# A change to a kernel

A Trainium2 kernel in raw Bass. Each change is traced through the code before it is run; then its result is given, and at the end why.

## The inputs

From the reference program:

~~~python
kernel_name = 'mk_pixart_seq_d4_seqx_r8_919e9a'
~~~

The reference program's inputs, by name, type and shape:

~~~text
x: float32 [8, 256, 128]
cond_1024: float32 [8, 128]
ctx_768: float32 [8, 1601, 96]
L0_xcond_ln1_w: float32 [128]
L0_xcond_ln1_b: float32 [128]
L0_xcond_g1_w: float32 [128, 128]
L0_xcond_g1_b: float32 [128]
L0_xcond_b1_w: float32 [128, 128]
L0_xcond_b1_b: float32 [128]
L0_xcond_ln2_w: float32 [128]
L0_xcond_ln2_b: float32 [128]
L0_xcond_g2_w: float32 [128, 128]
L0_xcond_g2_b: float32 [128]
L0_xcond_b2_w: float32 [128, 128]
L0_xcond_b2_b: float32 [128]
L0_xcond_sa_wq: float32 [128, 1024]
L0_xcond_sa_wkv: float32 [128, 2048]
L0_xcond_sa_wo: float32 [1024, 128]
L0_xcond_sa_bo: float32 [128]
L0_xcond_ca_lnc_w: float32 [96]
L0_xcond_ca_lnc_b: float32 [96]
L0_xcond_ca_wq: float32 [128, 1024]
L0_xcond_ca_wkv: float32 [96, 2048]
L0_xcond_ca_wo: float32 [1024, 128]
L0_xcond_ca_bo: float32 [128]
L0_xcond_ff_w1: float32 [128, 512]
L0_xcond_ff_b1: float32 [512]
L0_xcond_ff_w2: float32 [512, 128]
L0_xcond_ff_b2: float32 [128]
L1_xcond_W_ada: float32 [128, 768]
L1_xcond_b_ada: float32 [768]
L1_xcond_W_qkv: float32 [128, 384]
L1_xcond_b_qkv: float32 [384]
L1_xcond_W_proj: float32 [128, 128]
L1_xcond_b_proj: float32 [128]
L1_xcond_W_ctx: float32 [96, 128]
L1_xcond_b_ctx: float32 [128]
L1_xcond_W_q: float32 [128, 128]
L1_xcond_W_k: float32 [128, 128]
L1_xcond_W_v: float32 [128, 128]
L1_xcond_W_out: float32 [128, 128]
L1_xcond_b_out: float32 [128]
L1_xcond_W_fc1: float32 [128, 512]
L1_xcond_b_fc1: float32 [512]
L1_xcond_W_fc2: float32 [512, 128]
L1_xcond_b_fc2: float32 [128]
L2_xcond_n1_w: float32 [128, 256]
L2_xcond_n1_b: float32 [256]
L2_xcond_n2_w: float32 [128, 256]
L2_xcond_n2_b: float32 [256]
L2_xcond_n3_w: float32 [128, 256]
L2_xcond_n3_b: float32 [256]
L2_xcond_q1: float32 [128, 1024]
L2_xcond_k1: float32 [128, 1024]
L2_xcond_v1: float32 [128, 1024]
L2_xcond_o1_w: float32 [1024, 128]
L2_xcond_o1_b: float32 [128]
L2_xcond_q2: float32 [128, 1024]
L2_xcond_k2: float32 [96, 1024]
L2_xcond_v2: float32 [96, 1024]
L2_xcond_o2_w: float32 [1024, 128]
L2_xcond_o2_b: float32 [128]
L2_xcond_ff_w1: float32 [128, 1024]
L2_xcond_ff_b1: float32 [1024]
L2_xcond_ff_w2: float32 [512, 128]
L2_xcond_ff_b2: float32 [128]
L3_xcond_adaln_w: float32 [1152, 128]
L3_xcond_adaln_b: float32 [1152]
L3_xcond_qn_w: float32 [8]
L3_xcond_qn_b: float32 [8]
L3_xcond_kn_w: float32 [8]
L3_xcond_kn_b: float32 [8]
L3_xcond_ca_in_w: float32 [384, 128]
L3_xcond_ca_in_b: float32 [384]
L3_xcond_ca_out_w: float32 [128, 128]
L3_xcond_ca_out_b: float32 [128]
L3_xcond_cond_w: float32 [128, 96]
L3_xcond_cond_b: float32 [128]
L3_xcond_w1: float32 [512, 128]
L3_xcond_w3: float32 [512, 128]
L3_xcond_w2: float32 [128, 512]
~~~

## The kernel

This version passes the check below. Parts that the changes do not touch are left out, as marked.

~~~python
from contextlib import ExitStack
import concourse.bass as bass
from concourse import mybir
F32 = mybir.dt.float32
BF16 = mybir.dt.bfloat16
F16 = mybir.dt.float16
ALU = mybir.AluOpType
ACT = mybir.ActivationFunctionType
AX = mybir.AxisListType
P = 128
B, N, D = 8, 256, 128
M, DC = 1601, 96
H = 16
QT = N // P
CT = -(-M // P)
LAST = M - (CT - 1) * P
MP = CT * P
FF = 4
BANK = 512
EPS0, EPS1 = 1e-5, 1e-6
class Attention:
    def __init__(self, sub, wide, cross, rope=False, src=None, vbias=False):
        self.sub, self.wide, self.cross, self.rope = sub, wide, cross, rope
        self.src, self.vbias = src, vbias
        self.heads = 2 if wide else 4
        self.units = 2 * (H // self.heads)
        self.keys = M if cross else N
        self.kt = -(-self.keys // P)
        self.scale = float((64 if wide else 8) ** -0.5)
        self.dk = DC if (cross and wide) else D
        self.kc = [(a, min(BANK, self.keys - a)) for a in range(0, self.keys, BANK)]
        jobs = []
# ... lines 33 to 40 left out
        if cross:
            jobs += vals
            for h in range(self.heads):
                for q in range(QT):
                    jobs += [("max", (h, q), k) for k in range(len(self.kc))]
        else:
            jobs += [("max", (h, None), 0) for h in range(self.heads)] + vals
        self.jobs = jobs
        kinds = [kind for kind, _, _ in jobs]
        self.last_max = len(kinds) - 1 - kinds[::-1].index("max")
        self.last_val = len(kinds) - 1 - kinds[::-1].index("val")
        self.span = {k: range(kinds.index(k), kinds.index(k) + kinds.count(k)) for k in ("op", "val", "max")}
        full = [t for t in range(self.kt) if (t + 1) * P <= self.keys]
        rest = [t for t in range(self.kt) if (t + 1) * P > self.keys]
        if wide:
            self.chunks = [[[(h, i), (h, i + 1)] for h in range(2)] for i in full[::2]]
            self.chunks += [[[(0, t), (1, t)]] for t in rest]
        else:
            self.chunks = [[[(0, t), (1, t)], [(2, t), (3, t)]] for t in range(self.kt)]
        self.weigh = []
        for banks in self.chunks:
            blocks = [(h, k, 2 * i + m) for i, bank in enumerate(banks) for m, (h, k) in enumerate(bank)]
            tiles = sorted({k for _, k, _ in blocks})
            self.weigh.append([[one for one in blocks if one[1] == k] for k in tiles])
        C = len(self.chunks)
        self.head = min(2, C)
        self.steps = []
        for c in range(C):
            if c + self.head < C:
                self.steps += [("scores", c + self.head, i) for i in range(len(self.chunks[c + self.head]))]
            self.steps += [("values", c, i) for i in range(len(self.weigh[c]))]
        if self.head > 1:
            self.steps = []
            for c in range(2, C + 2):
                if c - 2 < C:
                    self.steps += [("values", c - 2, i) for i in range(len(self.weigh[c - 2]))]
                if c < C:
                    self.steps += [("scores", c, i) for i in range(len(self.chunks[c]))]
    def cost(self, kind, i, k):
        if kind == "val":
            return BANK
        if kind == "max":
            return self.kc[k][1] if self.cross else BANK
        w = (2 * N if self.wide else N) if i == 0 else self.kc[i - 1][1]
        if self.rope:
            return 4 * w if k else w
        return 2 * w
    def last_unit(self, u):
        n = self.units - 2 + u
        return n // 4, n % 4
    def rows(self, t):
        return min(P, self.keys - t * P)
    def sum_steps(self, c):
        return sum(1 if i == 0 or len(banks) == 1 else 2 for i, banks in enumerate(self.chunks[:c]))
    def slot_uses(self, r):
        return len(self.jobs[r::2])
WIDE = {0: Attention(0, True, False, rope=True), 1: Attention(1, True, True, rope=True),
        6: Attention(6, True, False), 7: Attention(7, True, True)}
NARROW = {3: Attention(3, False, False, vbias=True), 4: Attention(4, False, True, src=0),
          9: Attention(9, False, False), 10: Attention(10, False, True, src=1, vbias=True)}
ATT = {**WIDE, **NARROW}
FFN = {2: 0, 5: 1, 8: 2, 11: 3}
END = 12
NARROW_AT = {s: i for i, s in enumerate(NARROW)}
ATTS = [ATT[s] for s in sorted(ATT)]
def prelude(s):
    out = []
    if s == 1:
        out += [("ctx", s, j) for j in range(8)] + [("gate", s, 0)]
    if s in ATT and ATT[s].src is not None:
        out += [("src", s, j) for j in range(len(ATT[s].kc))]
    if s - 1 in FFN:
# ... lines 113 to 119 left out
LATENCY = {"ctx": 700, "gate": 700, "src": 500, "ln": 5000, "ff": 1200, "ffout": 1500, "hn": 4000}
def spread_over(t, costs):
    steps = len(t.steps)
    n = max(1, steps - 1)
    total, at, due = sum(c for c, _ in costs), 0, []
    for c, wait in costs:
        due.append(at + wait)
        at += c
    cuts = [sum(d < total * i / n for d in due) for i in range(1, n)]
    return cuts + [len(costs)] * (steps - n + 1)
SQ, SK, SV, SQS, SKS, SO = 0, 256, 384, 512, 768, 896
STAGE = SO + P
NQ, NK, NO, NV = 0, 4 * P, 8 * P, 12 * P
NCOLS = 12 * P + 4 * 32
N_MOD = 27
C_MODB = 0
C_LNW = C_MODB + N_MOD
C_LNB = C_LNW + 12
C_CLNW = C_LNB + 12
C_CLNB = C_CLNW + 1
C_SRCB = C_CLNB + 1
C_FFB = C_SRCB + 2
C_QB = C_FFB + 4 * 8
C_KB = C_QB + 16
C_NEGK = C_KB + 16
C_NEGQ = C_NEGK + 1
C_HEAD = C_NEGQ + 1
C_COND = C_HEAD + 4
C_END = C_COND + B
R_OUT = 0
R_VB = 12 * P
R_END = R_VB + 4 * P
K_ID, K_SEL = 0, P
K_END = 2 * P
# ... lines 154 to 170 left out
    def pre(self, b, s, u, c):
        return b * self.total + (self.base["pre", s, u] + c + self.credit)
    def at(self, b, t, g, c=0):
        i, v = g
        ph = ("att", t.sub)
        inc = self.inc[ph]
        fixed = self.base[ph] + v * inc + c + self.credit
        if not isinstance(i, int):
            return b * self.total + i * (4 * inc) + (fixed + self.gap[ph])
        return b * self.total + (fixed + 4 * i * inc + (self.gap[ph] if (i, v) != (0, 0) else 0))
def build(nc, a):
    with ExitStack() as ctx:
        def sb(name, shape, dt=F32):
            return ctx.enter_context(nc.sbuf_tensor(name, shape, dt))
        def psum(name, shape):
            return ctx.enter_context(nc.psum_tensor(name, shape, F32))
        def sem(name):
            return ctx.enter_context(nc.semaphore(name))
# ... lines 189 to 254 left out
        scores = psum("scores", [P, 2, 2 * BANK])
# ... lines 256 to 260 left out
        N_MOD_FIRST = 2 * CT
# ... lines 262 to 264 left out
        mod_scale = ff_g_flat[:, 0:12 * B].rearrange("p (m b) -> p m b", b=B)
        def units(per):
            def of(p):
                return per(ATT[p[1]]) if p[0] == "att" else 0
            return of
        def steps(kind, n=1, step=None):
            def of(p):
                if p[0] == "att":
                    return 0
                return n * sum(k == kind and step in (None, j) for k, _, j in prelude(p[1]))
            return of
        def ring_jobs(r):
            def of(p):
                if p[0] == "att":
                    return ATT[p[1]].slot_uses(r)
                return len(prelude(p[1])[r::2])
            return of
        def pass_end(n):
            return lambda p: n if p == ("pre", END, 1) else 0
        def count(name, of, credit=0):
            return Count(sem(name), of, credit)
        job_full = count("job_full", lambda p: sum(ring_jobs(r)(p) for r in range(2)))
        slot_free = [count(f"slot_free{r}", ring_jobs(r), 1) for r in range(2)]
        op_ready = count("op_ready", units(lambda t: t.ops), 1)
        rope_sum = count("rope_sum", units(lambda t: t.ops if t.rope else 0), 1)
        rope_high = count("rope_high", units(lambda t: t.ops if t.rope else 0))
        q_split = count("q_split", units(lambda t: 0 if t.wide else 1))
        max_ready = count("max_ready", units(lambda t: 1))
        shift_ready = count("shift_ready", units(lambda t: 1))
        scores_full = count("scores_full", units(lambda t: len(t.chunks)))
        exp_done = count("exp_done", units(lambda t: len(t.chunks)), 2)
        av_done = count("av_done", units(lambda t: len(t.chunks)), 2)
        o_copied = count("o_copied", units(lambda t: 0 if t.wide else 1))
        sums_spread = count("sums_spread", units(lambda t: 0 if t.wide else 1))
        inv_ready = count("inv_ready", units(lambda t: 1))
        attn_ready = count("attn_ready", units(lambda t: 1), 1)
        weight_step = count("weight_step", units(lambda t: t.sum_steps(len(t.chunks)) if t.wide else 0), 2)
        wide_sums = count("wide_sums", units(lambda t: 1 if t.wide else 0), 1)
        wide_projected = count("wide_projected", units(lambda t: 1 if t.wide else 0), 3)
        stage_used = count("stage_used", units(lambda t: 1 if t.wide else 0), 3)
        narrow_projected = count("narrow_projected", units(lambda t: 0 if t.wide else 1))
        stage_in = [count(f"stage_in{w}", units(lambda t: 4 if t.wide else 0)) for w in range(2)]
        wo_in = [count(f"wo_in{w}", units(lambda t: 4 if t.wide else 0)) for w in range(2)]
        x_in_done = count("x_in_done", pass_end(32))
        ctx_in_done = count("ctx_in_done", pass_end(64))
        x_done = count("x_done", lambda p: int(p[0] == "pre"))
        y_gated = count("y_gated", lambda p: {10: 1, END: 1}.get(p[1], 0) if p[0] == "pre" else 0)
        x_out_ready = count("x_out_ready", lambda p: int(p[:2] == ("pre", END)), 2)
        x_out_sent = count("x_out_sent", lambda p: 16 * (p[:2] == ("pre", END)))
        x_out_free = count("x_out_free", lambda p: int(p[:2] == ("pre", END)), 2)
        ab_ready = count("ab_ready", lambda p: int(p == ("pre", 0, 0)))
        ctx_stat = count("ctx_stat", steps("ctx", 1, 0))
        ctx_mv_ready = count("ctx_mv_ready", steps("ctx", 1, 0))
        ctx_var_ready = count("ctx_var_ready", steps("ctx", 1, 0))
        ctx_rstd_ready = count("ctx_rstd_ready", steps("ctx", 1, 0))
        ctx_norm_ready = count("ctx_norm_ready", steps("ctx", 1, 0))
        stat = count("stat", steps("ln"))
        mv_ready = count("mv_ready", steps("ln"))
        var_ready = count("var_ready", steps("ln"))
        rstd_ready = count("rstd_ready", steps("ln"))
        xn_ready = count("xn_ready", steps("ln"))
        diag_ready = count("diag_ready", steps("gate"))
        hn_step = count("hn_step", steps("hn", 5, 0))
        hn_rstd_ready = count("hn_rstd_ready", steps("hn", 2, 0))
        const_in = sem("const_in")
        init_done = sem("init_done")
        cond_ready = sem("cond_ready")
        mod_full = sem("mod_full")
        mod_step = sem("mod_step")
        waited_sp, waited_dve = sem("waited_sp"), sem("waited_dve")
        N_CONST = 10
        block = ctx.enter_context(nc.Block())
        def unit(t, n):
            return (n // 4, n % 4) if n < t.units else None
        def is_first(g):
            return isinstance(g[0], int) and tuple(g) == (0, 0)
        def pre_items(s, u):
            return [("pre", s, u, m) for m in range(len(prelude(s)))]
        def job_items(t, g, kinds=("op", "val", "max")):
            return [("job", t, g, j) for j, (kind, _, _) in enumerate(t.jobs) if kind in kinds]
        def plan(t, g, n1, n2, nxt):
            steps = len(t.steps)
            if n1 is None or is_first(g):
                if n1 is None:
                    items = pre_items(nxt.sub if nxt else END, 0) + (job_items(nxt, (0, 0)) if nxt else [])
                else:
                    items = pre_items(t.sub, 1) + job_items(t, n1)
                    if not t.cross:
                        items += job_items(t, n2, ("op",))
                cuts = [0] * (steps - 1) + [len(items)]
            else:
                items = job_items(t, n1) if t.cross else job_items(t, n1, ("val",))
                if not t.cross and n2 is not None:
                    items += job_items(t, n2, ("op",))
                cuts = [-(-len(items) * (n + 2) // (steps + 1)) for n in range(steps)]
            before = 0
            if t.cross:
                cuts = spread_over(t, [item_cost(one) for one in items])
            elif cuts[0] > 0 and not is_first(g) and n1 is not None:
                before = -(-len(items) // (steps + 1))
            cuts = [0, before] + cuts
            return [items[a0:a1] for a0, a1 in zip(cuts, cuts[1:])]
        def item_cost(one):
            if one[0] == "pre":
                kind = prelude(one[1])[one[3]][0]
                return LATENCY[kind], LATENCY[kind] if kind in ("ln", "hn", "ffout") else 0
            t, j = one[1], one[3]
            return t.cost(*t.jobs[j]), 0
        def prepared(t, g, n1, nxt):
            if n1 is not None:
                return t, n1
            return (nxt, (0, 0)) if nxt else None
        def uses(eng, t, nxt, one):
            def peeled(n):
                one(t, unit(t, n), unit(t, n + 1), unit(t, n + 2), nxt)
            if not t.wide:
                for n in range(t.units):
                    peeled(n)
                return
            peeled(0)
            with eng.Fori(0, t.units // 4 - 1) as i:
                def at(v):
                    return (i, v) if v < 4 else (i + 1, v - 4)
                for v in range(1, 5):
                    one(t, at(v), at(v + 1), at(v + 2), nxt)
            for n in range(t.units - 3, t.units):
                peeled(n)
        def whole_pass(eng, item, start, one):
            for it in pre_items(0, 0) + job_items(ATTS[0], (0, 0)):
                item(it)
            start(ATTS[0], (0, 0))
            for n, t in enumerate(ATTS):
                uses(eng, t, ATTS[n + 1] if n + 1 < len(ATTS) else None, one)
            for it in pre_items(END, 1):
                item(it)
        def maxima_ahead(t, n2):
            return job_items(t, n2, ("max",)) if not t.cross and n2 is not None else []
        def keys_from(t, u):
            if not t.cross:
                return (n_t if t.sub == 9 else h_t)[:, u, :]
            if t.src is not None or t.sub == 1:
                return src_t[:, u, :]
            return ctx_t[:, u, :]
        def norms_before(s, m):
            return sum(kind == "ln" for kind, _, _ in prelude(s)[:m])
        def attention_before(s):
            return ATTS[-1] if s == END else ATTS[[t.sub for t in ATTS].index(s) - 1]
        def projected(t):
            return wide_projected if t.wide else narrow_projected
        @block.sync
        def _(sp):
# ... lines 416 to 428 left out
            def load(b):
                full = (CT - 1) * P
                for u in range(2):
                    sp.dma_start(x_in[:, u, :, :], tokens[b, u, :, :, :]).then_inc(x_in_done.sem, 16)
                for u in range(2):
                    sp.dma_start(ctx_in[:, u, 0:CT - 1, :], context[b, u, 0:full, :].rearrange("(t p) d -> p t d", p=P))\
                        .then_inc(ctx_in_done.sem, 16)
                    sp.dma_start(ctx_in[0:LAST, u, CT - 1, :], context[b, u, full:M, :]).then_inc(ctx_in_done.sem, 16)
            def weights(b, t):
                w = SO if t.rope else SQS
                blob = a[f"wide{t.sub}"]
                def one(i, slot):
                    sp.wait_ge(stage_used.sem, stage_used.at(b, t, (i, 2 * slot), -2))
                    sp.sem_inc(waited_sp, 1)
                    sp.dma_start(stage[:, slot, 0:w], blob[i * 2 + slot, :, 0:w]).then_inc(stage_in[slot].sem, 16)
                    sp.wait_ge(wide_projected.sem, wide_projected.at(b, t, (i, 2 * slot), -2))
                    sp.sem_inc(waited_sp, 1)
                    sp.dma_start(wo_stage[:, slot, :], blob[i * 2 + slot, :, w:w + P]).then_inc(wo_in[slot].sem, 16)
                one(0, 0)
                one(0, 1)
                with sp.Fori(1, t.units // 4) as i:
                    one(i, 0)
                    one(i, 1)
# ... lines 452 to 470 left out
        def _(pool):
# ... lines 472 to 480 left out
            def program(b):
                def item(one):
                    if one[0] != "pre":
                        return
                    _, sp, u, m = one
                    kind, s, j = prelude(sp)[m]
                    if kind == "ctx" and j == 0:
                        pool.wait_ge(ctx_mv_ready.sem, ctx_mv_ready.pre(b, sp, u, 1))
                        pool.tensor_tensor(ctx_var[:, :], ctx_mv[:, :, 1], eps0[:, 0:CT], ALU.add)\
                            .then_inc(ctx_var_ready.sem, 1)
                        pool.wait_ge(ctx_var_ready.sem, ctx_var_ready.pre(b, sp, u, 1))
                        pool.tensor_tensor(ctx_rstd[:, :], ctx_var[:, :], minus_half[:, 0:CT], ALU.pow)\
                            .then_inc(ctx_rstd_ready.sem, 1)
                    elif kind == "ln":
                        n = norms_before(sp, m) + 1
                        eps = eps0 if s // 3 in (0, 2) else eps1
                        pool.wait_ge(mv_ready.sem, mv_ready.pre(b, sp, u, n))
                        pool.tensor_tensor(var[:, :], mv[:, :, 1], eps[:, 0:QT], ALU.add).then_inc(var_ready.sem, 1)
                        pool.wait_ge(var_ready.sem, var_ready.pre(b, sp, u, n))
                        pool.tensor_tensor(rstd[:, :], var[:, :], minus_half[:, 0:QT], ALU.pow).then_inc(rstd_ready.sem, 1)
                    elif kind == "hn" and j == 0:
                        pool.wait_ge(hn_step.sem, hn_step.pre(b, sp, u, 4))
                        pool.tensor_tensor(hn_var[:, :], hn_var[:, :], eps1[:, :], ALU.add)\
                            .then_inc(hn_rstd_ready.sem, 1)
                        pool.wait_ge(hn_rstd_ready.sem, hn_rstd_ready.pre(b, sp, u, 1))
                        pool.tensor_tensor(hn_rstd[:, :], hn_var[:, :], minus_half[:, 0:32], ALU.pow)\
                            .then_inc(hn_rstd_ready.sem, 1)
                def add_weights(t, g, c):
                    s = chunk_slot(t, g, c)
                    n = t.rows(t.chunks[c][0][0][1])
                    total = weight_sum[0:n, :, :]
                    block = probs[0:n, s, :].rearrange("p (h m n) -> p h m n", h=2, m=2)
                    pool.wait_ge(exp_done.sem, exp_done.at(b, t, g, c + 1))
                    if c == 0:
                        pool.wait_ge(wide_sums.sem, wide_sums.at(b, t, g, 0))
                        pool.tensor_tensor(total, block[:, :, 0, :], block[:, :, 1, :], ALU.add)\
                            .then_inc(weight_step.sem, 1)
                        return
                    if len(t.chunks[c]) == 1:
                        adds = [probs[0:n, s, 0:BANK].rearrange("p (h n) -> p h n", h=2)]
                    else:
                        adds = [block[:, :, m, :] for m in range(2)]
                    for m, one in enumerate(adds):
                        pool.wait_ge(weight_step.sem, weight_step.at(b, t, g, t.sum_steps(c) + m))
                        pool.tensor_tensor(total, total, one, ALU.add).then_inc(weight_step.sem, 1)
                def use(t, g, n1, n2, nxt):
                    if t.wide:
                        for c in range(t.head):
                            add_weights(t, g, c)
                    todo = plan(t, g, n1, n2, nxt)
                    for one in todo[0]:
                        item(one)
                    for (kind, c, i), items in zip(t.steps, todo[1:]):
                        if t.wide and kind == "scores" and i == len(t.chunks[c]) - 1:
                            add_weights(t, g, c)
                        for one in items:
                            item(one)
                whole_pass(pool, item, lambda t, g: None, use)
            with pool.Fori(0, B // 2) as b:
                program(b)
        @block.tensor
        def _(pe):
            def mm(out, lhs, rhs, start, stop):
                return pe.matmul(out, lhs, rhs, start=start, stop=stop, skip_group_check=True)
# ... lines 545 to 549 left out
            for m in range(N_MOD):
                silu = 6 <= m < 12 or m >= 18
                w = mod_w[:, m, :] if m < N_MOD_FIRST else mod_w_rest[:, m - N_MOD_FIRST, :]
                last = mm(scores[:, 0, m * B:(m + 1) * B], w,
                          cond_silu if silu else cols[:, C_COND:C_COND + B], True, True)
            last.then_inc(mod_full, 1)
            pe.wait_ge(init_done, 2)
            def program(b):
                def stored(sp, u, m):
                    pe.wait_ge(slot_free[m % 2].sem, slot_free[m % 2].pre(b, sp, u, m // 2 + 1))
                def pre(sp, u, m):
                    kind, s, j = prelude(sp)[m]
                    if kind == "ctx" and j == 0:
                        pe.wait_ge(ctx_in_done.sem, ctx_in_done.pre(b, END, 1, 64))
                    elif kind == "ctx" and j == 4:
                        pe.wait_ge(ctx_norm_ready.sem, ctx_norm_ready.pre(b, sp, u, 1))
                    elif kind == "gate":
                        pe.wait_ge(diag_ready.sem, diag_ready.pre(b, sp, u, 1))
                    elif kind == "ln":
                        pe.wait_ge(xn_ready.sem, xn_ready.pre(b, sp, u, norms_before(sp, m) + 1))
                    elif (kind == "ff" or kind == "hn") and j == 0:
                        stored(sp, u, m - 1)
                    elif kind == "hn":
                        pe.wait_ge(hn_step.sem, hn_step.pre(b, sp, u, 5))
                    pe.wait_ge(slot_free[m % 2].sem, slot_free[m % 2].pre(b, sp, u, m // 2))
                    out = ring[:, m % 2, :]
                    if kind == "ctx":
                        for i, t in enumerate(range(4 * (j % 4), min(4 * (j % 4) + 4, CT))):
                            n = P if t < CT - 1 else LAST
                            last = pe.transpose(out[0:DC, i * P:i * P + n], ctx_in[0:n, u, t, :], ident[0:n, 0:n])
                    elif kind == "gate":
                        last = mm(out[:, 0:3 * P], ones[:, :], gate_diag[:, :, :].rearrange("p a d -> p (a d)"), True, True)
                    elif kind == "src":
                        k, w = ATT[s].kc[j]
                        last = mm(out[:, 0:w], src_w[:, ATT[s].src, :], ctx_t[:, u, k:k + w], True, True)
                    elif kind == "ln":
                        for q in range(QT):
                            last = pe.transpose(out[:, q * P:(q + 1) * P], xn[:, q, :], ident)
                    elif kind == "hn":
                        flat = hn[:, :, :].rearrange("p (t h) d -> p t (h d)", t=QT)
                        for q in range(QT):
# ... lines 591 to 611 left out
                def weight(t, g, col, n):
                    if t.wide:
                        return stage[0:n, g[1] // 2, col:col + P]
                    i = 2 * g[0] + g[1] // 2
                    base = {SQ: NQ, SK: NK}[col] + i * P
                    return narrow_w[0:n, NARROW_AT[t.sub], base:base + P]
                def job(t, g, j):
                    kind, i, k = t.jobs[j]
                    u, r = g[1] % 2, j % 2
# ... lines 621 to 668 left out
                    last.then_inc(job_full.sem, 1)
                def item(one):
                    (pre if one[0] == "pre" else job)(*one[1:])
                def make_scores(t, g, c, i):
                    u = g[1] % 2
                    if c == 0 and i == 0:
                        pe.wait_ge(shift_ready.sem, shift_ready.at(b, t, g, 1))
                    if i == 0:
                        pe.wait_ge(exp_done.sem, exp_done.at(b, t, g, c - 1))
                    bank = t.chunks[c][i]
                    (h0, k0), (h1, k1) = bank
                    n = t.rows(k0)
                    out = scores[0:n, chunk_slot(t, g, c), i * BANK:(i + 1) * BANK]
                    if h0 == h1:
                        rhs = shift[:, u, h0, :].unsqueeze(1).broadcast_to([P, 2, N])
# ... lines 684 to 686 left out
                    if t.wide:
                        for m, (h, k) in enumerate(bank):
                            for part in range(2):
                                last = mm(out[:, m * N:(m + 1) * N], kop[:, u, h, k * P:k * P + n],
                                          qop[:, u, 2 * part + h, :], False, part == 1)
                    else:
                        last = mm(out, kop[:, u, 0, k0 * P:k0 * P + n], qop[:, u, h0:h0 + 2, :], False, True)
                    if i == len(t.chunks[c]) - 1:
                        last.then_inc(scores_full.sem, 1)
                def weigh_values(t, g, c, i):
                    u = g[1] % 2
                    if c == 0 and i == 0:
                        j = t.last_val
                        pe.wait_ge(slot_free[j % 2].sem, slot_free[j % 2].at(b, t, g, j // 2 + 1))
                        pe.wait_ge(attn_ready.sem, attn_ready.at(b, t, g, 0))
                    if i == 0:
                        pe.wait_ge(exp_done.sem, exp_done.at(b, t, g, c + 1))
                    for h, k, block in t.weigh[c][i]:
                        n = t.rows(k)
                        w = probs[0:n, chunk_slot(t, g, c), block * N:(block + 1) * N]
# ... lines 707 to 710 left out
                        last = mm(to, vals, w, k == 0, k == t.kt - 1)
                    if i == len(t.weigh[c]) - 1:
                        last.then_inc(av_done.sem, 1)
                def spread_sums(t, g):
                    if t.wide:
                        pe.wait_ge(weight_step.sem, weight_step.at(b, t, g, t.sum_steps(len(t.chunks))))
                        for h in range(2):
                            last = mm(o_acc[h * 64:(h + 1) * 64, N:2 * N], ones[:, 0:64], weight_sum[:, h, :], True, True)
                        last.then_inc(wide_sums.sem, 1)
                    else:
                        pe.wait_ge(o_copied.sem, o_copied.at(b, t, g, 1))
                        mm(o_acc[:, N:2 * N], sum_row, o_raw[:, :], True, True).then_inc(sums_spread.sem, 1)
                def init_y(t):
                    for u in range(2):
                        for q in range(QT):
                            mm(y_acc[:, u, q * P:(q + 1) * P], ones[0:1, :], rows[:, R_OUT + t.sub * P:R_OUT + (t.sub + 1) * P],
                               u == 0 and q == 0, False)
                def project(t, g):
                    u = g[1] % 2
                    if t.wide:
                        w = g[1] // 2
                        wo = wo_stage[:, w, :]
                        pe.wait_ge(wo_in[w].sem, wo_in[w].at(b, t, (g[0], 0), 16))
                    else:
                        gi = 2 * g[0] + g[1] // 2
                        wo = narrow_w[:, NARROW_AT[t.sub], NO + gi * P:NO + (gi + 1) * P]
                    pe.wait_ge(attn_ready.sem, attn_ready.at(b, t, g, 1))
                    for q in range(QT):
                        last = mm(y_acc[:, u, q * P:(q + 1) * P], attn[:, u, q * P:(q + 1) * P], wo, False, False)
                    last.then_inc(projected(t).sem, 1)
                def head(t, g, c):
                    if c < t.head:
                        for i in range(len(t.chunks[c])):
                            make_scores(t, g, c, i)
                def start(t, g):
                    head(t, g, 0)
                    head(t, g, 1)
                def use(t, g, n1, n2, nxt):
                    todo = plan(t, g, n1, n2, nxt)
                    for one in todo[0]:
                        item(one)
                    for (kind, c, i), items in zip(t.steps, todo[1:]):
                        (make_scores if kind == "scores" else weigh_values)(t, g, c, i)
                        for one in items:
                            item(one)
                    after = prepared(t, g, n1, nxt)
                    if after:
                        head(*after, 0)
                    spread_sums(t, g)
                    if after:
                        head(*after, 1)
                    for one in maxima_ahead(t, n2):
                        item(one)
                    if is_first(g):
                        init_y(t)
                    project(t, g)
                whole_pass(pe, item, start, use)
            with pe.Fori(0, B // 2) as b:
                program(b)
        @block.scalar
        def _(act):
            act.sem_inc(exp_done.sem, 2)
            act.sem_inc(stage_used.sem, 3)
            act.wait_ge(const_in, 16 * (N_CONST + 1))
            act.activation(cond_silu, cols[:, C_COND:C_COND + B], ACT.Silu).then_inc(cond_ready, 1)
            def copy(out, src, **kw):
                return act.activation(out, src, ACT.Identity, **kw)
            def program(b):
                def pre(sp, u, m):
                    kind, s, j = prelude(sp)[m]
                    if kind not in ("ctx", "src", "ff") or (kind == "ff" and FFN[s] >= 2 and j % 2):
                        return
                    act.wait_ge(job_full.sem, job_full.pre(b, sp, u, m + 1))
                    out = ring[:, m % 2, :]
                    if kind == "ctx":
# ... lines 786 to 789 left out
                        else:
                            last = copy(src_t[0:DC, u, a0:a0 + w], out[0:DC, 0:w], scale=cols[0:DC, C_CLNW:C_CLNW + 1],
                                        bias=cols[0:DC, C_CLNB:C_CLNB + 1])
                    elif kind == "src":
                        k, w = ATT[s].kc[j]
                        col = C_SRCB + ATT[s].src
# ... lines 796 to 804 left out
                    last.then_inc(slot_free[m % 2].sem, 1)
                def job(t, g, j):
                    kind, i, k = t.jobs[j]
                    u, r = g[1] % 2, j % 2
                    if kind == "max" or (kind == "op" and t.rope and k == 0):
                        return
                    if kind == "op" and t.rope:
                        act.wait_ge(rope_sum.sem, rope_sum.at(b, t, g, i + 1))
                        if i == 0:
# ... lines 814 to 854 left out
                    last.then_inc(slot_free[r].sem, 1)
                    if t.wide and j == t.last_val:
                        act.sem_inc(stage_used.sem, 1)
                def item(one):
                    (pre if one[0] == "pre" else job)(*one[1:])
                def exps(t, g, c):
                    act.wait_ge(scores_full.sem, scores_full.at(b, t, g, c + 1))
                    act.wait_ge(av_done.sem, av_done.at(b, t, g, c - 1))
                    if t.wide or (is_first(g) and c < 2):
                        done = (t.sum_steps(c - 1) if c >= 1 else -1) if t.wide else 0
                        act.wait_ge(weight_step.sem, weight_step.at(b, t, g, done))
                    n = t.rows(t.chunks[c][0][0][1])
                    w = len(t.chunks[c]) * BANK
                    s = chunk_slot(t, g, c)
                    act.activation(probs[0:n, s, 0:w], scores[0:n, s, 0:w], ACT.Exp, scale=t.scale)\
                        .then_inc(exp_done.sem, 1)
                def start(t, g):
                    for c in range(t.head):
                        exps(t, g, c)
                def use(t, g, n1, n2, nxt):
                    todo = plan(t, g, n1, n2, nxt)
                    for one in todo[0]:
                        item(one)
                    for (kind, c, i), items in zip(t.steps, todo[1:]):
                        if kind == "scores" and i == len(t.chunks[c]) - 1:
                            exps(t, g, c)
                        for one in items:
                            item(one)
                    if not t.wide:
                        act.wait_ge(av_done.sem, av_done.at(b, t, g, len(t.chunks)))
                        copy(o_raw[:, :], o_acc[:, 0:N]).then_inc(o_copied.sem, 1)
                    after = prepared(t, g, n1, nxt)
                    if after:
                        start(*after)
                whole_pass(act, item, start, use)
            with act.Fori(0, B // 2) as b:
                program(b)
        @block.vector
        def _(dve):
# ... lines 894 to 902 left out
            def wide_cols(c, n):
                return cols[:, c:c + n].unsqueeze(2).broadcast_to([P, n, B])
            by_mod = mod_flat.rearrange("p b m -> p m b")
            dve.wait_ge(mod_full, 1)
            mod_psum = scores[:, 0, 0:N_MOD * B].rearrange("p (m b) -> p m b", b=B)
            dve.tensor_tensor(mod_raw, mod_psum, wide_cols(C_MODB, N_MOD), ALU.add).then_inc(mod_step, 1)
            dve.wait_ge(mod_step, 1)
            dve.tensor_scalar(mod_scale, mod_raw[:, 0:24:2, :], 1.0, None, ALU.add).then_inc(mod_step, 1)
            dve.wait_ge(mod_step, 2)
            dve.tensor_tensor(by_mod[:, 0:24:2, :], mod_scale, wide_cols(C_LNW, 12), ALU.mult)
# ... lines 913 to 917 left out
            def program(b):
                def gate_of(u, s):
                    return gate_rows[:, u, s - 9, :].unsqueeze(1).broadcast_to([P, QT, P])
                def tokens(sp, u):
# ... lines 922 to 929 left out
                    t = attention_before(sp)
                    dve.wait_ge(projected(t).sem, projected(t).at(b, t, t.last_unit(u), 1))
                    y = y_acc[:, u, :].rearrange("p (q d) -> p q d", q=QT)
                    if t.sub >= 9:
# ... lines 934 to 985 left out
                def gate(sp, u, m):
                    dve.wait_ge(ab_ready.sem, ab_ready.pre(b, 0, 0, 1))
                    dve.tensor_tensor(gate_diag[:, :, :], ident.unsqueeze(1).broadcast_to([P, 3, P]),
                                      ab[:, u, 24:27].unsqueeze(2).broadcast_to([P, 3, P]), ALU.mult)\
                        .then_inc(diag_ready.sem, 1)
                    dve.wait_ge(job_full.sem, job_full.pre(b, sp, u, m + 1))
                    dve.tensor_copy(gate_rows[:, u, :, :], ring[:, m % 2, 0:3 * P].rearrange("p (a d) -> p a d", a=3))\
                        .then_inc(slot_free[m % 2].sem, 1)
                def headnorm(sp, u, m, j):
                    def step(n):
                        dve.wait_ge(hn_step.sem, hn_step.pre(b, sp, u, n))
                    def spread(v):
                        return v[:, :].unsqueeze(2).broadcast_to([P, 32, 8])
# ... lines 999 to 1018 left out
                def feed_forward(sp, u, m, s, j):
                    if FFN[s] < 2 or j % 2 == 0:
                        return
                    dve.wait_ge(job_full.sem, job_full.pre(b, sp, u, m + 1))
                    dve.wait_ge(slot_free[(m - 1) % 2].sem, slot_free[(m - 1) % 2].pre(b, sp, u, (m - 1) // 2 + 1))
                    for n in range(2):
                        c = j - 1 + n
                        col = C_FFB + FFN[s] * 8 + FF + c
                        last = dve.scalar_tensor_tensor(ff_h[:, c, :], ring[:, m % 2, n * N:(n + 1) * N],
                                                        cols[:, col:col + 1], ff_g[:, c, :], ALU.add, ALU.mult)
                    last.then_inc(slot_free[m % 2].sem, 1)
                def ff_output(sp, u, m, s):
                    r = m % 2
                    dve.wait_ge(job_full.sem, job_full.pre(b, sp, u, m + 1))
                    y = ring[:, r, 0:QT * D].rearrange("p (q d) -> p q d", q=QT)
                    if sp != END:
                        dve.tensor_tensor(x[:, u, :, :], x[:, u, :, :], y, ALU.add).then_inc(slot_free[r].sem, 1)
                        return
                    dve.tensor_tensor(xn[:, :, :], y, gate_of(u, s), ALU.mult).then_inc(slot_free[r].sem, 1)
                    dve.wait_ge(slot_free[r].sem, slot_free[r].pre(b, sp, u, m // 2 + 1))
                    dve.wait_ge(x_out_free.sem, x_out_free.pre(b, END, u, -1))
                    dve.tensor_tensor(x_out[:, u, :, :], x[:, u, :, :], xn[:, :, :], ALU.add).then_inc(x_out_ready.sem, 1)
# ... lines 1041 to 1054 left out
                def columns(t, i):
                    return (0, 2 * N if t.wide else N) if i == 0 else t.kc[i - 1]
                def low_parts(t, g, i):
# ... lines 1058 to 1080 left out
                    last.then_inc(op_ready.sem, 1)
                def job(t, g, j):
                    kind, i, k = t.jobs[j]
                    u, r = g[1] % 2, j % 2
                    if t.rope and t.cross and kind == "val" and i == 0:
                        low_parts(t, g, t.ops - 1)
                    if kind == "val":
                        return
                    if kind == "max":
                        h, q = i
                        dve.wait_ge(job_full.sem, job_full.at(b, t, g, j + 1))
                        w = t.kc[k][1]
                        if q is None:
                            src = ring[:, r, 0:QT * w].rearrange("p (q k) -> p q k", q=QT)
                            dst = max_part[:, u, 2 * h:2 * h + 2, 0]
                        else:
                            src, dst = ring[:, r, 0:w], max_part[:, u, 2 * h + q, k:k + 1]
                        dve.tensor_reduce(dst, src, AX.X, ALU.max).then_inc(slot_free[r].sem, 1)
                        return
                    if not t.rope:
                        dve.wait_ge(slot_free[r].sem, slot_free[r].at(b, t, g, j // 2 + 1))
                        low_parts(t, g, i)
# ... lines 1103 to 1108 left out
                    else:
                        dve.wait_ge(op_ready.sem, op_ready.at(b, t, g, max(i - 1, 0)))
                    table = rope_sin if k else rope_cos
                    tab, src = table[:, a0:a0 + w], ring[:, r, 0:w]
# ... lines 1113 to 1123 left out
                    if i >= 1:
                        low_parts(t, g, i - 1)
                    if i == t.ops - 1 and not t.cross:
                        low_parts(t, g, i)
                def item(one):
                    (pre if one[0] == "pre" else job)(*one[1:])
                def shifts(t, g):
                    u = g[1] % 2
                    nq = t.heads * QT
                    parts = len(t.kc) if t.cross else 1
                    j = t.last_max
                    dve.wait_ge(slot_free[j % 2].sem, slot_free[j % 2].at(b, t, g, j // 2 + 1))
                    dve.tensor_reduce(max_neg[:, u, 0:nq], max_part[:, u, 0:nq, 0:parts], AX.X, ALU.max, negate=True)\
                        .then_inc(max_ready.sem, 1)
                    dve.wait_ge(max_ready.sem, max_ready.at(b, t, g, 1))
                    dve.tensor_tensor(shift[:, u, 0:t.heads, :].rearrange("p h (q k) -> p (h q) k", q=QT),
                                      ident_bf[:, :].unsqueeze(1).broadcast_to([P, nq, P]),
                                      max_neg[:, u, 0:nq].unsqueeze(2).broadcast_to([P, nq, P]), ALU.mult)\
                        .then_inc(shift_ready.sem, 1)
                def normalise(t, g):
                    u = g[1] % 2
                    made = wide_sums if t.wide else sums_spread
                    dve.wait_ge(made.sem, made.at(b, t, g, 1))
                    dve.reciprocal(o_inv[:, :], o_acc[:, N:2 * N]).then_inc(inv_ready.sem, 1)
                    dve.wait_ge(inv_ready.sem, inv_ready.at(b, t, g, 1))
                    dve.tensor_tensor(attn[:, u, :], o_acc[:, 0:N] if t.wide else o_raw[:, :], o_inv[:, :], ALU.mult)\
                        .then_inc(attn_ready.sem, 1)
                def use(t, g, n1, n2, nxt):
                    for items in plan(t, g, n1, n2, nxt):
                        for one in items:
                            item(one)
                    after = prepared(t, g, n1, nxt)
                    if after and (t.cross or n1 is None or is_first(g)):
                        shifts(*after)
                    normalise(t, g)
                    for one in maxima_ahead(t, n2):
                        item(one)
                    if maxima_ahead(t, n2):
                        shifts(t, n2)
                whole_pass(dve, item, shifts, use)
            with dve.Fori(0, B // 2) as b:
                program(b)
def chunk_slot(t, g, c):
    return (c + g[1] * len(t.chunks)) % 2
def _pad(w, n):
    import numpy as np
    out = np.zeros((n, *w.shape[1:]), np.float32)
    out[:w.shape[0]] = w
    return out
def _swapped(w):
    return w.reshape(w.shape[0], -1, 2)[:, :, ::-1].reshape(w.shape)
# ... lines 1175 to 1179 left out
        def twice(w, at):
            for h in range(2):
                one = w[:, g * P + h * 64:g * P + (h + 1) * 64]
                out[g, :, at + h * P:at + h * P + 64] = one
                out[g, :, at + h * P + 64:at + (h + 1) * P] = one
# ... lines 1185 to 1192 left out
def _spread(w):
    import numpy as np
    lead = w.shape[:-1]
    v = w.reshape(*lead, 4, 4, 1, 8)
    return np.broadcast_to(v, (*lead, 4, 4, 4, 8)).reshape(*lead, 4, P)
def kernel(**inputs):
    import numpy as np
    import concourse.bacc as bacc
    from concourse.bass_utils import run_bass_kernel_spmd
    i = {k: np.asarray(v) for k, v in inputs.items()}
    def w(layer, name):
        return i[f"L{layer}_xcond_{name}"]
# ... lines 1205 to 1220 left out
    def on_diagonal(v):
        out = np.zeros((P, P), f32)
        out[np.arange(P), np.arange(P)] = np.tile(v, H)
        return out
    narrow = [
        (qkv[:, 0:P], qkv_b[0:P], qkv[:, P:2 * P], qkv_b[P:2 * P], qkv[:, 2 * P:], qkv_b[2 * P:], w(1, "W_proj")),
        (w(1, "W_q"), zero, w(1, "W_k"), zero, w(1, "W_v"), zero, w(1, "W_out")),
        (on_diagonal(w(3, "qn_w")), np.tile(w(3, "qn_b"), H), on_diagonal(w(3, "kn_w")), np.tile(w(3, "kn_b"), H),
# ... lines 1229 to 1232 left out
    for m, (_, bias) in enumerate(mods):
# ... lines 1234 to 1243 left out
    for n, (_, bq, _, bk, _, _, _) in enumerate(narrow):
# ... lines 1245 to 1257 left out
    for n, one in enumerate(narrow):
# ... lines 1259 to 1264 left out
    for n, (wq, _, wk, _, wv, _, wo) in enumerate(narrow):
# ... lines 1266 to 1294 left out
    drams = {k: nc.dram_tensor(f"in_{k}", v.shape, mybir.dt.from_np(v.dtype), kind="ExternalInput").ap()
             for k, v in arrays.items()}
    drams["out"] = nc.dram_tensor("out", (B, N, D), F32, kind="ExternalOutput").ap()
# ... lines 1298 to 1301 left out
~~~

## The check

Each version is built for the chip and then run in the instruction-level simulator with its race detector on. The run must end, and the outputs must be finite and agree with the reference within bounds. A version can fail by a data race, a semaphore race, a deadlock, NaN or inf, wrong values, a read of memory that it has not written, or a refusal by the build. The simulator fills memory that was never written with NaN and refuses most reads of bytes that still belong to an earlier tile.

## Change 1, to the kernel above

~~~diff
--- before.py
+++ after.py
@@ -65,17 +65,11 @@
         C = len(self.chunks)
         self.head = min(2, C)
         self.steps = []
-        for c in range(C):
-            if c + self.head < C:
-                self.steps += [("scores", c + self.head, i) for i in range(len(self.chunks[c + self.head]))]
-            self.steps += [("values", c, i) for i in range(len(self.weigh[c]))]
-        if self.head > 1:
-            self.steps = []
-            for c in range(2, C + 2):
-                if c - 2 < C:
-                    self.steps += [("values", c - 2, i) for i in range(len(self.weigh[c - 2]))]
-                if c < C:
-                    self.steps += [("scores", c, i) for i in range(len(self.chunks[c]))]
+        for c in range(self.head, C + self.head):
+            if c < C:
+                self.steps += [("scores", c, i) for i in range(len(self.chunks[c]))]
+            self.steps += [("values", c - self.head, i) for i in range(len(self.weigh[c - self.head]))]
+        self.steps_before_projection = [kind for kind, _, _ in self.steps].index("values")
     def cost(self, kind, i, k):
         if kind == "val":
             return BANK
@@ -335,7 +329,7 @@
         N_CONST = 10
         block = ctx.enter_context(nc.Block())
         def unit(t, n):
-            return (n // 4, n % 4) if n < t.units else None
+            return (n // 4, n % 4) if 0 <= n < t.units else None
         def is_first(g):
             return isinstance(g[0], int) and tuple(g) == (0, 0)
         def pre_items(s, u):
@@ -374,27 +368,29 @@
             if n1 is not None:
                 return t, n1
             return (nxt, (0, 0)) if nxt else None
-        def uses(eng, t, nxt, one):
+        def uses(eng, t, prev, nxt, one):
             def peeled(n):
-                one(t, unit(t, n), unit(t, n + 1), unit(t, n + 2), nxt)
+                one(t, [unit(t, n + k) for k in range(-1, 3)], (prev, nxt))
             if not t.wide:
                 for n in range(t.units):
                     peeled(n)
                 return
             peeled(0)
+            peeled(1)
             with eng.Fori(0, t.units // 4 - 1) as i:
                 def at(v):
                     return (i, v) if v < 4 else (i + 1, v - 4)
-                for v in range(1, 5):
-                    one(t, at(v), at(v + 1), at(v + 2), nxt)
-            for n in range(t.units - 3, t.units):
+                for v in range(2, 6):
+                    one(t, [at(v + k) for k in range(-1, 3)], (prev, nxt))
+            for n in range(t.units - 2, t.units):
                 peeled(n)
-        def whole_pass(eng, item, start, one):
+        def whole_pass(eng, item, start, one, end=lambda t: None):
             for it in pre_items(0, 0) + job_items(ATTS[0], (0, 0)):
                 item(it)
             start(ATTS[0], (0, 0))
             for n, t in enumerate(ATTS):
-                uses(eng, t, ATTS[n + 1] if n + 1 < len(ATTS) else None, one)
+                uses(eng, t, ATTS[n - 1] if n else None, ATTS[n + 1] if n + 1 < len(ATTS) else None, one)
+            end(ATTS[-1])
             for it in pre_items(END, 1):
                 item(it)
         def maxima_ahead(t, n2):
@@ -523,7 +519,8 @@
                     for m, one in enumerate(adds):
                         pool.wait_ge(weight_step.sem, weight_step.at(b, t, g, t.sum_steps(c) + m))
                         pool.tensor_tensor(total, total, one, ALU.add).then_inc(weight_step.sem, 1)
-                def use(t, g, n1, n2, nxt):
+                def use(t, units_, around):
+                    (_, g, n1, n2), nxt = units_, around[1]
                     if t.wide:
                         for c in range(t.head):
                             add_weights(t, g, c)
@@ -727,6 +724,8 @@
                                u == 0 and q == 0, False)
                 def project(t, g):
                     u = g[1] % 2
+                    if is_first(g):
+                        init_y(t)
                     if t.wide:
                         w = g[1] // 2
                         wo = wo_stage[:, w, :]
@@ -745,11 +744,17 @@
                 def start(t, g):
                     head(t, g, 0)
                     head(t, g, 1)
-                def use(t, g, n1, n2, nxt):
+                def use(t, units_, around):
+                    (g0, g, n1, n2), (prev, nxt) = units_, around
                     todo = plan(t, g, n1, n2, nxt)
                     for one in todo[0]:
                         item(one)
-                    for (kind, c, i), items in zip(t.steps, todo[1:]):
+                    for n, ((kind, c, i), items) in enumerate(zip(t.steps, todo[1:])):
+                        if n == t.steps_before_projection:
+                            if g0 is not None:
+                                project(t, g0)
+                            elif prev:
+                                project(prev, prev.last_unit(1))
                         (make_scores if kind == "scores" else weigh_values)(t, g, c, i)
                         for one in items:
                             item(one)
@@ -761,10 +766,9 @@
                         head(*after, 1)
                     for one in maxima_ahead(t, n2):
                         item(one)
-                    if is_first(g):
-                        init_y(t)
-                    project(t, g)
-                whole_pass(pe, item, start, use)
+                def end(t):
+                    project(t, t.last_unit(1))
+                whole_pass(pe, item, start, use, end)
             with pe.Fori(0, B // 2) as b:
                 program(b)
         @block.scalar
@@ -871,7 +875,8 @@
                 def start(t, g):
                     for c in range(t.head):
                         exps(t, g, c)
-                def use(t, g, n1, n2, nxt):
+                def use(t, units_, around):
+                    (_, g, n1, n2), nxt = units_, around[1]
                     todo = plan(t, g, n1, n2, nxt)
                     for one in todo[0]:
                         item(one)
@@ -1148,7 +1153,8 @@
                     dve.wait_ge(inv_ready.sem, inv_ready.at(b, t, g, 1))
                     dve.tensor_tensor(attn[:, u, :], o_acc[:, 0:N] if t.wide else o_raw[:, :], o_inv[:, :], ALU.mult)\
                         .then_inc(attn_ready.sem, 1)
-                def use(t, g, n1, n2, nxt):
+                def use(t, units_, around):
+                    (_, g, n1, n2), nxt = units_, around[1]
                     for items in plan(t, g, n1, n2, nxt):
                         for one in items:
                             item(one)
~~~

### Trace

1. Hunks in order.
 - `self.steps`: for `head` 2, each chunk's order becomes scores c, then values c-head (it was values c-2, then scores c). `steps_before_projection` is new.
 - `unit`: rejects n < 0.
 - `uses`/`whole_pass`: a four-unit window plus `(prev, nxt)`; two units peeled in front, two behind, loop v in 2..5; new `end`.
 - Pool, ACT and DVE `use`: signature only.
 - `project`: `init_y` moves into it (`y_acc`).
 - PE `use`: `project` runs one unit later, before the first values step (`attn`, `y_acc`, `wide_projected`, `narrow_projected`, `attn_ready`); `end` projects the last unit.

2. The unit windows. Wide `units` = 2*(16//2) = 16, and the loop has 16//4-1 = 3 trips. Peeled: 0 and 1. Trip i=0 covers units 2..5, i=1 covers 6..9, i=2 covers 10..13; then 14 and 15. At i=2, v=5 the window ends at `at(7)` = (3,3), unit 15, which exists. For unit 0, `unit(t,-1)` gives None. Sixteen units, each once.

3. Does `init_y` run more than once per layer? `is_first(g)` needs an int pair (0,0). Only `peeled(1)` passes g0=(0,0); loop trips carry a register, with v from 1 upward. It runs once, ahead of the first projection of that layer.

4. Is `attn[:, u, :]` overwritten before the delayed projection reads it? `normalise(g)` writes half g%2, last read by `project(g-2)`, now issued in `use(g-1)`. `normalise(g)` waits `made.at(b, t, g, 1)`, incremented by a matmul in `spread_sums(g)`, later on PE. The Trainium skill's TensorE page says MATMULs complete in program order, so that wait covers the read.

5. Does `y_acc` collide, being [u=2][256] fp32 = 2 KiB per partition, one bank? `tokens` for u=0 waits for unit 14's projection, issued in `use(15)`. Unit 15's projection comes in the next layer's first use. Between them PE's "ln" item waits `xn_ready`, which DVE produces afterwards. The body of `tokens` is partly left out; the printed waits keep the order.

6. Can an "ln" item come on PE before the projection it depends on? In self attention the index of "values" is 0, so nothing but `todo[0]` precedes it, and that is empty for first and last units. In cross attention the index is 2. An "ln" is due at its start plus 5000, well past two steps for step spans near 600 to 1500. No cycle from there.

7. Now the step order in wide cross attention. M=1601 gives kt=13, full tiles 0..11, so 6 chunks of two banks and one of one bank: C=7, head=2. New steps: 0 (scores,2,0), 1 (scores,2,1), 2 (values,0,0), 3 (values,0,1), 4 (scores,3,0), and so on; 9 scores steps + 13 values steps = 22, n=21.

8. Does the score tile itself have a free slot? `make_scores` waits `exp_done.at(b, t, g, c - 1)`. With the credit of 2 that asks for exps 0..c-2. For c=2 that is exp 0, made in `start`. This closes.

9. What does ACT wait for at the same step? `exps(t, g, c)` is called at the last scores step of c and waits `av_done.at(b, t, g, c - 1)`. For c=2 it needs values of chunk 0 complete. PE increments `av_done` only at `i == len(t.weigh[c]) - 1`, i=1 for chunk 0, which is step 3. So ACT, at step 1, stands until PE passes step 3. Under the old order PE had issued these values before scores 2.

10. Does PE have work between step 1 and step 3 that needs ACT? PE issues the items of step 1 after (scores,2,1), and those of step 2 after (values,0,0). ACT runs step 1's items only after `exps`, since the call precedes `for one in items`. The ring has two slots: `pe.wait_ge(slot_free[m % 2].sem, slot_free[m % 2].pre(b, sp, u, m // 2))` makes item m wait until item m-2 is drained. Three items over steps 1 and 2, the first drained by ACT, would therefore lock.

11. Count them for layer 1, unit (0,0). It is first, so items = `pre_items(t.sub, 1) + job_items(t, n1)`, spread by `spread_over`. `prelude(1)` begins with `[("ctx", s, j) for j in range(8)]`, each 700 with no wait, then the gate. So ctx m is due at 700·m.

12. The total. ctx and gate: 6300. Maxima: 4·1601 = 6404. Ops, if each of the five pieces has a w job and a 4w job: 5·(512+1601) = 10565. Vals, taken as four jobs: 2048. One "ln": 5000. About 30317, or 1444 per step. The job list and the prelude's tail are partly left out, so this total is an estimate.

13. With 1444 per step: step 0 takes ctx 0, 1, 2 (due 0, 700, 1400). Step 1 takes ctx 3, 4 (2100, 2800; limit 2887). Step 2 takes ctx 5, 6 (3500, 4200; limit 4331). ctx 3 needs ctx 1 drained and ctx 4 needs ctx 2; ACT does both at step 0. ctx 5 needs ctx 3 drained.

14. Who drains ctx? ACT `pre` returns early only for kinds outside "ctx", "src", "ff", and ends with `last.then_inc(slot_free[m % 2].sem, 1)`. So ACT drains ctx 3, in its step-1 items, after `exps(2)`. PE waits at ctx 5 before (values,0,1); ACT waits at `exps(2)` for that matmul's `av_done`. Neither moves.

15. Does the estimate matter? Without the "ln" the total is 25317, 1206 per step: ctx 2 and 3 fall in step 1, ctx 4 and 5 in step 2, and ctx 4 waits for ctx 2. With spans from 1050 to 3500, totals of about 22000 to 73500, steps 1 and 2 always hold at least three ctx items. The cycle does not rest on the unseen lines.

16. Is there another such place? In layer 1's middle units, by the same estimate (19017, 906 per step), val 3 and max 0 fall in step 13, max 1 in step 14. max 1 (job 15) needs val 3 (job 13), which ACT drains after `exps(5)`, which needs (values,3,1) at step 15. The same cycle.

17. Weighing. The delayed projection, the window arithmetic and `init_y` close. The reversed step order puts ACT's `exps` wait ahead of the values that free it, with ACT-drained ring items in between on PE. It is reached in the first pass, layer 1, unit 0, on every schedule, as both queues run in program order. No earlier fault was found: layer 0 has C=1 and no scores step. The forecast is a deadlock.

Verdict before the run: it deadlocks (chance of passing: 4 in 100).

### Result

The version deadlocked.

~~~text
DeadlockException: Deadlock detected!
simulate(): machine quiescent with 14 timeline(s) still parked — deadlock:
  Core 0: ACT waits for PE, PE waits for ACT.
  The program has branches, so an instruction said to be still to come may never run.
  Core 0: ACT is stuck at I-15273 (RegisterAlu, just before kernel.py:873): av_done (Sem111) is 18 and must be >= 19. PE I-2287 (Matmult, kernel.py:541) adds 1 on each pass of its loop, and PE is stuck in that loop at I-3160; 367 more instructions would add to it.
  Core 0: PE is stuck at I-3160 (Matmult, kernel.py:576): slot_free1 (Sem102) is 70 and must be >= 71. ACT I-15174 (Activation, kernel.py:781) adds 1 on each pass of its loop, and ACT is stuck in that loop at I-15273; 647 more instructions would add to it.
  Core 0: DVE is stuck at I-20636 (TensorCopy, kernel.py:997): job_full (Sem100) is 159 and must be >= 163. PE I-2210 (Matmult, kernel.py:584) adds 1 on each pass of its loop, and PE is stuck in that loop at I-3160; 1349
~~~

## Trying a fix

Steps 9 and 14 found it. Layer 0's 16 units plus the credit of 2 give ACT's `av_done` 18; 19 is layer 1's first chunk. PE stands at `slot_free1` 70, needing 71; DVE's `job_full` wait only follows. Values must precede the scores of `c`.

~~~diff
--- before.py
+++ after.py
@@ -67,7 +67,7 @@
         self.steps = []
         for c in range(self.head, C + self.head):
+            self.steps += [("values", c - self.head, i) for i in range(len(self.weigh[c - self.head]))]
             if c < C:
                 self.steps += [("scores", c, i) for i in range(len(self.chunks[c]))]
-            self.steps += [("values", c - self.head, i) for i in range(len(self.weigh[c - self.head]))]
         self.steps_before_projection = [kind for kind, _, _ in self.steps].index("values")
     def cost(self, kind, i, k):
~~~

Values `c - 2` again go out on PE before the ring items around `exps(c)`, so `av_done` can reach 19. `steps_before_projection` becomes 0 everywhere. The delayed `project` then waits for the same `attn_ready` count as the values step after it; only `wo_in` is added, and its reload needs projections already issued. The risk is in the left-out `y_acc` reads, which seem ordered by `xn_ready`. A pass is likely. Chance of passing: 90 in 100.

The patched version passed the check.

The run confirms that values `c - 2` before scores `c` ends the deadlock, on the simulator and not on a chip, and it is a cure. It gives up the scores-first order: in cross attention the delayed projection no longer follows scores 2. "Values must precede the scores" is too strong. The scores may stay first if ACT's `exps(c)` and Pool's `add_weights(c)` move to the last values step of `c - 2`; no run tested that.

## Why change 1 failed

The deciding rule comes from the code: each engine's waits stand in its program order, and a wait must not stand ahead of work that its own producer needs first. Before the change the `if self.head > 1:` block replaced the scores-first loop with values c-2 before scores c. The change kept the loop and dropped that block.

A chip would hang too: the Trainium skill's page on hangs names unsatisfiable semaphore waits as a cause, and its PSUM page makes ScalarE strict FIFO and matmuls in order.

The trace in hindsight. The forecast was right, and by the real cause. Steps 9, 10, 13 and 14 decided it. One sentence is too wide: step 14 says that ACT's `pre` returns early only for kinds outside "ctx", "src" and "ff", but it also returns for an "ff" item with odd `j` where `FFN[s] >= 2`. No ctx item is touched by that, so the conclusion of step 14 holds.

DVE's target at `gate`, item 8, is its base plus 9. With 163 wanted the base is 154, so a `job_full` of 159 means that ctx 0 to 4 were issued and PE stood at ctx 5. Its exact step rests on the estimate of step 12.

Steps 12 and 16 rest on the left-out job list, step 5 partly on `tokens`, and step 6 on rough step spans. The second cycle in step 16 was not seen in a run; the patched version lacks it, since values c-2 precede scores c there too. The delayed projection and the moved `init_y` of steps 3 to 5 remain in the patched version, which passed. Step 6's index of 2 for cross attention becomes 0 there.

To carry over. When a change reorders steps shared by several engines, check for each wait whether the producer's step now comes later, and whether the producer has work before it that needs something the waiting engine does only after that wait, such as the draining of ring items here. A removed override may have been the order actually in force.
